# A change to a kernel

A Trainium2 kernel in Tile. Each change is traced through the code before it is run; then its result is given, and at the end why.

## The inputs

From the reference program:

~~~python
kernel_name = 'mk_conv_seq_d4_conv_nchw192_4d2840'
~~~

The reference program's inputs, by name, type and shape:

~~~text
x: float32 [4, 192, 64, 64]
L0_conv_gamma1: float32 [192]
L0_conv_beta1: float32 [192]
L0_conv_gamma2: float32 [192]
L0_conv_beta2: float32 [192]
L0_conv_temperature: float32 [6, 1, 1]
L0_conv_w_qkv: float32 [576, 192]
L0_conv_w_proj: float32 [192, 192]
L0_conv_w_p: float32 [18, 192, 3, 3]
L0_conv_b_p: float32 [18]
L0_conv_w_d: float32 [192, 192, 3, 3]
L0_conv_w_fc1: float32 [192, 768]
L0_conv_b_fc1: float32 [768]
L0_conv_w_fc2: float32 [768, 192]
L0_conv_b_fc2: float32 [192]
L1_conv_g_w: float32 [96, 192]
L1_conv_g_b: float32 [96]
L1_conv_theta_w: float32 [96, 192]
L1_conv_theta_b: float32 [96]
L1_conv_phi_w: float32 [96, 192]
L1_conv_phi_b: float32 [96]
L1_conv_W_w: float32 [192, 96]
L1_conv_W_b: float32 [192]
L2_conv_n1g: float32 [192]
L2_conv_n1b: float32 [192]
L2_conv_qkv_w: float32 [576, 192]
L2_conv_qkv_b: float32 [576]
L2_conv_temp: float32 [6, 1, 1]
L2_conv_rpb: float32 [225, 6]
L2_conv_proj_w: float32 [192, 192]
L2_conv_proj_b: float32 [192]
L2_conv_hft_w: float32 [192, 1, 3, 3]
L2_conv_hft_b: float32 [192]
L2_conv_n2g: float32 [192]
L2_conv_n2b: float32 [192]
L2_conv_fc1_w: float32 [768, 192]
L2_conv_fc1_b: float32 [768]
L2_conv_sgn_g: float32 [384]
L2_conv_sgn_b: float32 [384]
L2_conv_sg_w: float32 [384, 1, 3, 3]
L2_conv_sg_b: float32 [384]
L2_conv_fc2_w: float32 [192, 384]
L2_conv_fc2_b: float32 [192]
L3_conv_w1: float32 [48, 192]
L3_conv_gamma: float32 [48]
L3_conv_beta: float32 [48]
L3_conv_running_mean: float32 [48]
L3_conv_running_var: float32 [48]
L3_conv_w2: float32 [1728, 48]
L3_conv_b2: float32 [1728]
L3_conv_bias: float32 [192]
~~~

## The kernel

This version passes the check below. Parts that the changes do not touch are left out, as marked.

~~~python
from contextlib import ExitStack
import numpy as np
import concourse.bass as bass
import concourse.tile as tile
from concourse import mybir
from concourse.masks import make_identity
from concourse._compat import with_exitstack
F32 = mybir.dt.float32
I32 = mybir.dt.int32
AF = mybir.ActivationFunctionType
ALU = mybir.AluOpType
AX = mybir.AxisListType
PSUM = bass.MemoryType.PSUM
DRAM = bass.MemoryType.DRAM
B, C, H, W = 4, 192, 64, 64
HW = H * W
P = 96
NCH = 8
CN = HW // NCH
HEADS = 6
NEG = -1.0e30
WP = 66
NT = 33
XNW = WP * WP + 4
# ... lines 25 to 29 left out
QN, G, EXTRA = 256, 4, 2
NQ, NG = HW // QN, HW // 128 // G
WS, STRIDE, PAD = 8, 6, 3
NWIN = 11
SW = STRIDE * NWIN + 2
WG = 4
# ... lines 36 to 46 left out
GATE_PE, HFT_PE = (0, 1), (0, 1, 2, 3, 4)
@with_exitstack
def conv_seq_kernel(ctx: ExitStack, tc: tile.TileContext, a, out: bass.AP):
    nc = tc.nc
    big = ctx.enter_context(tc.tile_pool(name="big", bufs=2))
    wpool = ctx.enter_context(tc.tile_pool(name="weights", bufs=1))
    stats = ctx.enter_context(tc.tile_pool(name="stats", bufs=2))
    dram = ctx.enter_context(tc.tile_pool(name="tables", bufs=1, space=DRAM))
    def const(shape, name):
        return wpool.tile(shape, F32, tag=name, name=name)
    def load(name, shape, src):
        t = const(shape, name)
        nc.sync.dma_start(out=t, in_=src)
        return t
    n96 = sum(2 * n for _, n in _V96) + len(_V96_ONE)
    v96 = load("v96", [P, n96], a["v96"])
    V = {}
    at = 0
    for name, n in _V96:
        V[name] = v96[:, at : at + 2 * n].rearrange("p (k n) -> p k n", k=2)
        at += 2 * n
    for name in _V96_ONE:
        V[name] = v96[:, at : at + 1]
        at += 1
    n128 = sum(m * n for _, m, n in _V128)
    v128 = load("v128", [128, n128], a["v128"])
    at = 0
# ... lines 74 to 96 stand in the diff
        return t
    def thick(name, m, pool):
# ... lines 99 to 120 stand in the diff
    nc.sync.dma_start(out=qkvT[:P], in_=a["qkvT"].rearrange("(k p) n -> p k n", p=P))
    nc.sync.dma_start(out=qkvT[P : P + 1, 1, :], in_=a["qkvb"])
    bias = const([128, 3, 2, WS * WS], "bias")
    N1 = 2 * WS - 1
    with tc.tile_pool(name="rpb", bufs=1) as rp:
# ... lines 126 to 132 left out
        for e in range(HEADS):
            for ix in range(WS):
                rows = shifted[:, e, :].rearrange("p (r c) -> p r c", c=N1)[:, WS - 1 - ix : 2 * WS - 1 - ix, 0:WS]
# ... lines 136 to 166 left out
    def folded(name, gamma, beta, bias_):
        n = a[name].shape[1]
        to = dram.tile([P, 2, n], F32, tag=f"scaled_{name}", name=f"scaled_{name}")
        b2 = const([128, n // 128], f"bias_{name}")
        with tc.tile_pool(name="fold", bufs=1) as fp, tc.tile_pool(name="foldps", bufs=1, space=PSUM) as pp:
# ... lines 172 to 184 left out
    fc1_dram, fc1_bias = folded("fc1", V["l0_g2"], V["l0_b2"], V["l0_bfc1"])
    fc1b_dram, fc1b_bias = folded("fc1T", V["l2_n2g"], V["l2_n2b"], V["l2_fc1b"])
    with tc.tile_pool(name="foldq", bufs=1, space=PSUM) as pp:
# ... lines 188 to 198 left out
    def diagonals(name, w, m, taps, pool):
        p = w.shape[0]
        t = pool.tile([p, m, len(taps), p], F32, tag=f"diag_{name}", name=f"diag_{name}")
        for k in range(m):
            for j, tap in enumerate(taps):
                nc.gpsimd.tensor_scalar_mul(t[:, k, j, :], ident[:p, :p], w[:, k, tap : tap + 1])
        return t
    outb = const([P, 2], "outb")
    with tc.tile_pool(name="outb", bufs=1, space=PSUM) as pp:
# ... lines 208 to 212 left out
    with tc.tile_pool(name="zero", bufs=1) as zp:
        zero = zp.tile([128, 4 * C], F32, tag="zero", name="zero")
        nc.gpsimd.memset(zero, 0.0)
        for i in range(2):
            t = dram.tile([TROWS, 4 * C], F32, tag=f"table{i}", name=f"table{i}")
            first, last = 2 * WP + 2, WP + 1 + NT * 128
            nc.sync.dma_start(out=t[0:128], in_=zero)
            nc.sync.dma_start(out=t[128:first], in_=zero[: first - 128])
            nc.sync.dma_start(out=t[last : last + 128], in_=zero)
# ... lines 222 to 228 stand in the diff
        pv = ps.tile([128, 512], F32, tag=tag, name=f"pv_{name}", bufs=1)[:, 0:q]
        for k in range(m):
            for j in range(4):
# ... lines 232 to 236 left out
        nc.scalar.activation(r, pv, AF.Sqrt, bias=eps)
        nc.vector.reciprocal(r, r)
        return r
    def spread_quarters(r, n, p, ps, name):
        pb = ps.tile([128, 512], F32, tag="n", name=f"pb_{name}")[:p, :n]
# ... lines 242 to 252 stand in the diff
        yield
        r = inverse_deviation(sq, n, mean192, sb, ps, name, tag)
        yield
        pb = spread_quarters(r, n, P, ps, name)
        for k in range(2):
            of, to, r = d[:, k, :], dst[:, k] if rows else dst[:, k, :], pb
            if rows:
                of, r = (t.rearrange("p (r c) -> p r c", r=rows) for t in (of, r))
            if affine is None:
                nc.vector.tensor_tensor(to, of, r, ALU.mult)
# ... lines 263 to 274 stand in the diff
        idx = pool.tile([128, NT, 9], I32, name=f"idx_{b}", tag="idx")
        xn = big.tile([P, 2, XNW], F32, tag="x", name=f"xn_{b}")
        xnv = xn[:, :, 0 : WP * WP].rearrange("p k (r c) -> p k r c", r=WP)
        for k in range(2):
            nc.gpsimd.memset(xn[:, k, 0:MID], 0.0)
            nc.gpsimd.memset(xn[:, k, 65 * WP : XNW], 0.0)
            nc.gpsimd.memset(
                xn[:, k, 2 * WP - 1 : 65 * WP - 1].rearrange("p (r c) -> p r c", c=WP)[:, :, 0:2], 0.0
            )
            nc.gpsimd.memset(xnv[:, k, 64, 65:66], 0.0)
        with ExitStack() as s:
            sb = s.enter_context(tc.tile_pool(name="l0a", bufs=2))
            s1 = s.enter_context(tc.tile_pool(name="l0a1", bufs=1))
            ps = s.enter_context(tc.tile_pool(name="l0aps", bufs=2, space=PSUM))
            for i in range(NCH):
                xi = sb.tile([P, 2, CN], F32, tag="xi", name=f"xi_{b}_{i}")
                nc.sync.dma_start(out=xi, in_=given(b)[:, :, bass.ts(i, CN)])
                layer_norm(
# ... lines 293 to 298 stand in the diff
                for j in range(G):
                    t0 = (g * G + j) * 128 + MID
                    pt = ps.tile([128, C], F32, tag="tr", name=f"pt_{b}_{g}_{j}")
                    for k in range(2):
                        nc.tensor.transpose(pt[:, bass.ts(k, P)], xn[:, k, t0 : t0 + 128], ident[:P, :P])
                    nc.scalar.copy(tt[:, j, :], pt)
                for q in range(4):
                    e = g * G * 128 + (2 - q // 2) * WP + 2 - q % 2
# ... lines 307 to 342 left out
            nc.vector.tensor_scalar(pos, fr, -1.0, 1.0, ALU.mult, ALU.add)
            nc.vector.scalar_tensor_tensor(
                fl[:, :, 0:9], fl[:, :, 0:9], float(WP), fl[:, :, 9:18], ALU.mult, ALU.add
            )
            nc.vector.tensor_scalar(idx, fl[:, :, 0:9], float(MID), None, ALU.add)
        return pos, fr, idx
    def gather(b, s, at, m2):
# ... lines 350 to 355 stand in the diff
        hs = keep.tile([128, 15, C], F32, tag="hs", name=f"hs_{b}")
        count = 0
        for taps in TAPS:
            acc = [ps.tile([128, 512], F32, tag=f"h{h}", name=f"h{h}_{b}_{taps[0]}") for h in range(2)]
            for t in range(NT):
                e = t * 128 + MID
                xo = sb.tile([128, 2, C], F32, tag="xo", name=f"xo_{b}_{t}_{taps[0]}")
                if len(taps) == 2:
# ... lines 364 to 395 left out
        sb = s.enter_context(tc.tile_pool(name="l0c", bufs=1))
        pg = ps.tile([128, 512], F32, tag="h0", name=f"pg_{b}")[:P, 0 : 2 * C].rearrange("p (k o) -> p k o", k=2)
        for c in range(2):
            for m in range(14):
                rows = slice(0, 128 if m < 13 else 64)
# ... lines 401 to 405 left out
        ts = sb.tile([P, 2, C], F32, tag="ts", name=f"ts_{b}")
# ... lines 407 to 416 left out
        for c in range(2):
            pu = ps.tile([128, 512], F32, tag=f"h{c}", name=f"pu_{b}_{c}")[:P, 0 : 2 * C].rearrange("p (m c) -> p m c", m=2)
            for m, (w, split) in enumerate(((wkT, wk_long), (wvT, wv_long))):
                cols = bass.ts(c, P)
# ... lines 421 to 456 left out
        for h in range(2):
            nc.vector.tensor_scalar_mul(att[:, h, :], att[:, h, :], den[:, h : h + 1])
            pw = ps.tile([128, 512], F32, tag=f"h{h}", name=f"pw_{b}_{h}")[:P, 0:C]
            nc.tensor.matmul(pw, lhsT=att[:, h, :], rhs=wprojT[:, h, :], start=True, stop=True)
            nc.vector.tensor_scalar_mul(wc[:, h, :], pw, rv[:, h : h + 1])
            yield
        for k in range(2):
            pm = ps.tile([128, 512], F32, tag=f"h{k}", name=f"pm2_{b}_{k}")[:P, 0:C]
            for h in range(2):
                nc.tensor.matmul(
                    pm, lhsT=wv[:, h, bass.ts(k, P)], rhs=wc[:, h, :], start=h == 0, stop=h == 1
# ... lines 468 to 533 stand in the diff
            keep = s.enter_context(tc.tile_pool(name="l1", bufs=1))
            sb = s.enter_context(tc.tile_pool(name="l1a", bufs=2))
            ps = s.enter_context(tc.tile_pool(name="l1ps", bufs=2, space=PSUM))
            ps1 = s.enter_context(tc.tile_pool(name="l1ps1", bufs=1, space=PSUM))
            step = 0
            if beside is not None:
                beside = beside(s)
            sc = big.tile([128, NG, G, QN], F32, tag="x", name=f"sc_{b}")
            if beside is None:
                extra = NG
                se = big.tile([128, extra, G, QN], F32, tag="x", name=f"se_{b}")
            else:
                extra = EXTRA
                se = keep.tile([128, extra, G, QN], F32, name=f"se_{b}", tag="se")
            slots = [sc[:, g] for g in range(NG)] + [se[:, g] for g in range(extra)]
            xs, ths, tops = {}, {}, {}
            def slot(i, g):
# ... lines 551 to 557 stand in the diff
                ths[i] = sb.tile([P, QN], F32, tag="th", name=f"ths_{b}_{i}")
                nc.scalar.activation(ths[i], p, AF.Identity, bias=V["l1_thetab"])
            def score(i, g):
                p = ps.tile([128, G, QN], F32, tag="s", name=f"s_{b}_{i}_{g}")
                for t in range(G):
                    nc.tensor.matmul(p[:, t, :], lhsT=ph[:, bass.ts(G * g + t, 128)], rhs=ths[i], start=True, stop=True)
                to = slot(i, g)
                nc.scalar.copy(to, p)
# ... lines 566 to 588 left out
            def finish(i, y):
                rd = sb.tile([P + 1, QN], F32, tag="rd", name=f"rd_{b}_{i}")
                nc.vector.reciprocal(rd[P : P + 1, :], y[P : P + 1, :])
                pd = ps1.tile([P, QN], F32, tag="a", name=f"pd_{b}_{i}")
                nc.tensor.matmul(pd, lhsT=ones[P : P + 1, :P], rhs=rd[P : P + 1, :], start=True, stop=True)
                nc.vector.tensor_tensor(y[:P], y[:P], pd, ALU.mult)
                x = xs.pop(i)
                for h in range(2):
# ... lines 597 to 603 stand in the diff
                    i, g = divmod(k, NG)
                    if g == 0:
                        load(i)
# ... lines 607 to 634 left out
    def windows(b, oi, load_image):
        inside = slice(PAD, PAD + W)
        with ExitStack() as s:
            sb = s.enter_context(tc.tile_pool(name="l2a", bufs=2))
            s1 = s.enter_context(tc.tile_pool(name="l2a1", bufs=1))
            ps = s.enter_context(tc.tile_pool(name="l2aps", bufs=1, space=PSUM))
            ps2 = s.enter_context(tc.tile_pool(name="l2aps2", bufs=2, space=PSUM))
            sets = []
            for j in range(2):
                xs = s1.tile([P + 1, 2, WS, SW], F32, tag=f"xs{j}", name=f"xs{j}_{b}")
# ... lines 645 to 654 left out
            given, norms, xws, qws = {}, {}, {}, {}
            def new_rows(wr):
                top = STRIDE * wr - PAD
                r0, r1 = (PAD if wr == 0 else WS - STRIDE), min(WS, H - top)
                return r0, r1, top + r0
# ... lines 660 to 666 stand in the diff
                    norms[wr] = layer_norm_steps(
                        given.pop(wr), (r1 - r0) * W, sets[wr % 2][0][:P, :, r0:r1, inside], s1, ps, f"l2n1_{b}_{wr}",
                        rows=r1 - r0, tag="n", bufs=1,
                    )
                next(norms[wr], None)
            def shared(wr, i):
                to, of = sets[wr % 2][i], sets[1 - wr % 2][i]
                r1 = new_rows(wr)[1]
# ... lines 675 to 680 left out
            def project_rows(wr, h):
                xs, qs, ks = sets[wr % 2]
                r0, r1, _ = new_rows(wr)
                rows, n = slice(r0, r1), (r1 - r0) * W
# ... lines 685 to 708 left out
            def scores(wr, g):
                qw, ks = qws[wr], sets[wr % 2][2]
                p = ps.tile([128, 3, 512], F32, tag="s", name=f"s_{b}_{wr}_{g}")
                for w in range(WG):
                    of = min(WG * g + w, NWIN - 1)
                    for h in range(2):
                        for e in range(3):
                            rows = slice(32 * e, 32 * e + 32)
# ... lines 717 to 736 left out
                sums = sb.tile([128, WG // 2, HEADS], F32, tag="sums", name=f"es_{b}_{wr}_{g}")
# ... lines 738 to 783 left out
            def collect(wr):
# ... lines 785 to 789 left out
                if wr > 0:
                    prev = ots.pop(wr - 1)
                    for of in ((slice(0, P + HEADS), 0), (slice(0, P), 1)):
                        to = ot[of + (slice(0, WS - STRIDE),)]
                        nc.gpsimd.tensor_add(to, to, prev[of + (slice(STRIDE, WS),)])
            def ended(wr):
                top = STRIDE * wr - PAD
                last = top + STRIDE if wr < NWIN - 1 else H
# ... lines 798 to 810 left out
            def finish(wr, h):
                d0, d1, n, at = ended(wr)
# ... lines 813 to 822 left out
            load(0)
            load(1)
            with tc.manual_schedule():
                for wr in range(2):
                    for _ in range(3):
                        norm(wr)
                    shared(wr, 0)
                for h in range(2):
# ... lines 831 to 846 stand in the diff
                            if due is not None:
                                outputs(*due)
                                if g == 0 and pair == 0:
                                    collect(wr - 1)
                            due = ops
                            if g == 0 and wr + 1 < NWIN:
                                project_rows(wr + 1, pair)
                            if wr > 0 and g == 1 and pair == 0:
# ... lines 855 to 860 stand in the diff
                            for i in (1, 2):
                                shared(wr + 1, i)
                            queries(wr + 1)
                            inputs(wr + 1)
                        if g == 2 and wr + 2 < NWIN:
# ... lines 866 to 873 left out
    def strips(held):
        tiles = {}
        def get(i):
            if i not in tiles:
                t = tiles[i] = held[:, i % held.shape[1]]
                nc.gpsimd.memset(t[:, :, :, 0:1], 0.0)
                nc.gpsimd.memset(t[:, :, :, W + 1 : W + 2], 0.0)
                if i == 0:
                    nc.gpsimd.memset(t[:, :, 0, 1 : W + 1], 0.0)
                if i == NCH - 1:
                    nc.gpsimd.memset(t[:, :, 9, 1 : W + 1], 0.0)
            return tiles[i]
        def share(i):
            if i > 0:
                nc.gpsimd.tensor_copy(get(i - 1)[:, :, 9, 1 : W + 1], get(i)[:, :, 1, 1 : W + 1])
                nc.gpsimd.tensor_copy(get(i)[:, :, 0, 1 : W + 1], get(i - 1)[:, :, 8, 1 : W + 1])
        return get, share
    def depthwise(strip, w, k, diag, taps, acc, ps, name):
# ... lines 892 to 920 stand in the diff
                        )
                    nc.scalar.activation(pr[:, h, :], p, AF.Identity, bias=V["l2_projb"][:, h])
                sums = [pr.rearrange("p k n -> p (k n)").rearrange("p (r c) -> p r c", c=W)]
                for lev in range(3):
                    src = sums[-1]
                    nr, ncol = src.shape[1], src.shape[2]
                    pairs = src.rearrange("p (r e) c -> p e r c", e=2)
# ... lines 928 to 943 left out
                for k in range(2):
                    nc.scalar.activation(
                        t[:, k, 1:9, 1 : W + 1], pr[:, k, :].rearrange("p (r c) -> p r c", c=W), AF.Copy, scale=3.0
                    )
                    for e in range(2):
                        to = t[:, k, 1 + e : 9 : 2, 1 : W + 1].rearrange("p r (c f) -> p r c f", f=2)
                        mean = sums[1][:, 4 * k : 4 * k + 4, :]
                        nc.vector.tensor_tensor(to, to, mean.unsqueeze(3).to_broadcast([P, 4, 32, 2]), ALU.subtract)
                share(i)
# ... lines 953 to 984 stand in the diff
                        nc.tensor.matmul(
                            p, lhsT=fc1b[:, k, bass.ts(m, 128)], rhs=hn[:, k, :], start=k == 0, stop=k == 1
                        )
                    nc.scalar.activation(
                        (z1 if m < 3 else z2)[:, m % 3, :], p, AF.Gelu, bias=fc1b_bias[:, m : m + 1]
                    )
            def gate(i):
                z2 = z2s.pop(i)
# ... lines 993 to 1002 left out
                for m in range(3):
                    nc.scalar.activation(
                        t[:, m, 1:9, 1 : W + 1], z2[:, m, :].rearrange("p (r c) -> p r c", c=W), AF.Identity,
                        bias=V["l2_sgnb"][:, m], scale=V["l2_sgng"][:, m],
                    )
                share(i)
            def narrow(i):
                cols = bass.ts(i, CN)
# ... lines 1011 to 1017 stand in the diff
                for h in range(2):
                    p = ps.tile([128, CN], F32, tag="h", name=f"f2_{b}_{i}_{h}")[:P]
                    for m in range(3):
                        nc.tensor.matmul(p, lhsT=fc2b[:, m, bass.ts(h, P)], rhs=z1[:, m, :], start=m == 0, stop=m == 2)
                    nc.vector.scalar_tensor_tensor(
                        x[:, h, cols], p, V["l2_fc2b"][:, h], x[:, h, cols], ALU.add, ALU.add,
                        accum_out=sums[:, h, i : i + 1],
# ... lines 1025 to 1050 stand in the diff
            t = s1.tile([48, 2], F32, name=f"t_{b}", tag="t")
            nc.scalar.activation(t[:, 1:2], rvar, AF.Sqrt, bias=eps[:48])
            nc.vector.reciprocal(t[:, 1:2], t[:, 1:2])
# ... lines 1054 to 1060 stand in the diff
                        pw[:, h, tap : tap + 1], lhsT=w2T[:, tap, bass.ts(h, P)], rhs=t[:, 0:1], start=True, stop=True
                    )
            w = s1.tile([P, 2, 4], F32, name=f"w3_{b}", tag="w")
            nc.vector.tensor_tensor(w, pw, V["l3_b2"][:, :, 0:4], ALU.add)
            xv = x.rearrange("p k (r c) -> p k r c", c=W)
            dst = out[b].rearrange("(k p) h w -> p k (h w)", p=P)
            R = 16
            for i in range(H // R):
# ... lines 1069 to 1071 left out
                for k in range(2):
                    src = xv[:, k, R * i : R * i + R]
                    up = xv[:, k, R * i - 1 + a0 : R * i + R - 1]
                    nc.vector.tensor_scalar(
                        ov[:, k, :, 1:W], src[:, :, 0 : W - 1], w[:, k, 3:4], V["l3_bias"][:, k], ALU.mult, ALU.add
                    )
                    nc.vector.tensor_copy(ov[:, k, :, 0:1], V["l3_bias"][:, k].unsqueeze(1).to_broadcast([P, R, 1]))
                    for tap, to, of in (
                        (1, ov[:, k, a0:, :], up),
                        (0, ov[:, k, a0:, 1:W], up[:, :, 0 : W - 1]),
                        (2, ov[:, k, a0:, 0 : W - 1], up[:, :, 1:W]),
# ... lines 1083 to 1088 stand in the diff
            done = 0
            def go(step):
                nonlocal done
                upto = GATHER_STEPS + 1 if step is None else GATHER_STEPS * step // (NQ * NG)
                while done < upto:
                    done += 1
# ... lines 1095 to 1100 stand in the diff
        sb = s.enter_context(tc.tile_pool(name="l0first", bufs=1))
        m2 = stats.tile([P, 2, C], F32, tag="m2", name="m2_0")
# ... lines 1103 to 1131 stand in the diff
    return np.concatenate([v[0], v[1]], axis=1)
def _arrays(i):
    T = lambda v: np.ascontiguousarray(v.T)
    vec = {
        "l0_g1": i["L0_conv_gamma1"], "l0_b1": i["L0_conv_beta1"], "l0_g2": i["L0_conv_gamma2"],
        "l0_b2": i["L0_conv_beta2"], "l0_bfc2": i["L0_conv_b_fc2"],
# ... lines 1138 to 1151 left out
    tap = np.arange(9)
    p0 = np.concatenate(
# ... lines 1154 to 1191 left out
~~~

## The check

Each version is built for the chip and then run in the instruction-level simulator with its race detector on. The run must end, and the outputs must be finite and agree with the reference within bounds. A version can fail by a data race, a semaphore race, a deadlock, NaN or inf, wrong values, a read of memory that it has not written, or a refusal by the build. The simulator fills memory that was never written with NaN and refuses most reads of bytes that still belong to an earlier tile. Tile gives a tile its slot at its first write; tiles of one tag take their slots in the order in which the code first writes them, while other ready work may be reordered; a deadlock over slots is found when the kernel is built.

## Change 1, to the kernel above

~~~diff
--- before.py
+++ after.py
@@ -74,23 +74,8 @@
     for name, m, n in _V128:
         V[name] = v128[:, at : at + m * n].rearrange("p (m n) -> p m n", m=m)
         at += m * n
-    wp = const([P, 2, 9, 32], "wp")
-    nc.vector.memset(wp, 0.0)
-    for k in range(2):
-        nc.sync.dma_start(out=wp[:, k, :, 0:18], in_=a["wp"][P * k : P * k + P])
-    bp = const([128, 1], "bp")
-    nc.vector.memset(bp, 0.0)
-    for q in range(4):
-        nc.sync.dma_start(out=bp[32 * q : 32 * q + 18, :], in_=a["bp"])
-    p0 = load("p0", [128, NT, 18], a["p0"])
     def halves(name, pool=None):
-        n = a[name].shape[1]
-        src = a[name].rearrange("(k p) n -> p k n", p=P)
-        if pool is None:
-            return load(name, [P, 2, n], src)
-        t = pool.tile([P, 2, n], F32, tag=name, name=name)
-        nc.sync.dma_start(out=t, in_=src)
-        return t
+        return halves_of(name, a[name].rearrange("(k p) n -> p k n", p=P), pool or wpool)
     def halves_of(name, src, pool):
         t = pool.tile(list(src.shape), F32, tag=name, name=name)
         nc.sync.dma_start(out=t, in_=src)
@@ -99,22 +84,6 @@
         t = pool.tile([128, m, a[name].shape[1]], F32, tag=name, name=name)
         nc.sync.dma_start(out=t, in_=a[name].rearrange("(m p) n -> p m n", p=128))
         return t
-    wkT = halves("wkT")
-    def long(name):
-        n = a[name].shape[1]
-        lo, hi = const([128, n], f"{name}_lo"), const([128, n], f"{name}_hi")
-        nc.sync.dma_start(out=lo, in_=a[name][64:C])
-        nc.sync.dma_start(out=hi[64:128], in_=a[name][0:64])
-        return lo, hi
-    wk_long, wv_long = long("wkT"), long("wvT")
-    wd = const([128, 14, C], "wd")
-    nc.sync.dma_start(out=wd[:, 0:14:3, :], in_=a["wd"][0:128, 0:9:2, :])
-    nc.sync.dma_start(out=wd[0:64, 1:14:3, :], in_=a["wd"][128:C, 0:9:2, :])
-    nc.sync.dma_start(out=wd[64:128, 1:12:3, :], in_=a["wd"][0:64, 1:9:2, :])
-    nc.sync.dma_start(out=wd[:, 2:12:3, :], in_=a["wd"][64:C, 1:9:2, :])
-    wvT = halves("wvT")
-    wv = halves("wv")
-    wprojT = halves("wprojT")
     thetaT, phiT, gT = halves("thetaT"), halves("phiT"), halves("gT")
     wW = load("wW", [P, C], a["wW"])
     qkvT = const([P + 1, 2, 3 * C], "qkvT")
@@ -222,7 +191,7 @@
             nc.sync.dma_start(out=t[last + 128 : TROWS], in_=zero[: TROWS - last - 128])
             tables.append(t)
     xn_drams = [dram.tile([P, 2, XNW], F32, tag=f"xnd{i}", name=f"xnd{i}") for i in range(2)]
-    x_dram = dram.tile([P, 2, HW], F32, tag="xd", name="xd")
+    x_drams = [dram.tile([P, 2, HW], F32, tag=f"xd{i}", name=f"xd{i}") for i in range(2)]
     def inverse_deviation(sq, n, mean, sb, ps, name, tag):
         p, m, _ = sq.shape
         q = n // 4
@@ -242,11 +211,12 @@
         for j in range(4):
             nc.tensor.matmul(pb[:, bass.ts(j, n // 4)], lhsT=spread[:, j, :p], rhs=r, start=True, stop=True)
         return pb
-    def layer_norm_steps(src, n, dst, sb, ps, name, affine=None, rows=None, tag="v", bufs=2):
+    def layer_norm_steps(src, n, dst, sb, ps, name, affine=None, rows=None, tag="v", bufs=2, own=""):
         pm = ps.tile([128, 512], F32, tag="n", name=f"pm_{name}")[:P, :n]
         for k in range(2):
             nc.tensor.matmul(pm, lhsT=mean192, rhs=src[:, k, :], start=k == 0, stop=k == 1)
-        d = sb.tile([P, 2, 512], F32, tag="ln_d", name=f"d_{name}", bufs=bufs)[:, :, :n]
+        d = sb.tile([P, 2, 512], F32, tag=f"ln_d{own}", name=f"d_{name}", bufs=bufs)[:, :, :n]
+        dst = d if dst is None else dst
         nc.vector.tensor_tensor(d, src, pm.unsqueeze(1).to_broadcast([P, 2, n]), ALU.subtract)
         sq = sb.tile([P, 2, 512], F32, tag="ln_sq", name=f"sq_{name}")[:, :, :n]
         nc.scalar.activation(sq, d, AF.Square)
@@ -263,12 +233,17 @@
             else:
                 nc.vector.tensor_tensor(of, of, r, ALU.mult)
                 nc.scalar.activation(to, of, AF.Identity, bias=affine[1][:, k], scale=affine[0][:, k])
+        return dst
     def layer_norm(*args, **kw):
-        for _ in layer_norm_steps(*args, **kw):
-            pass
+        steps = layer_norm_steps(*args, **kw)
+        while True:
+            try:
+                next(steps)
+            except StopIteration as end:
+                return end.value
     def given(b):
         return a["x"][b].rearrange("(k p) h w -> p k (h w)", p=P)
-    def offsets(b, pool):
+    def offsets(b, pool, beside=None):
         table = tables[b % len(tables)]
         pos = pool.tile([128, NT, 18], F32, name=f"pos_{b}", tag="pos")
         fr = pool.tile([128, NT, 18], F32, name=f"fr_{b}", tag="fr")
@@ -293,6 +268,18 @@
                     xi, CN, xnv[:, :, 1 + 8 * i : 9 + 8 * i, 1:65], sb, ps, f"l0_{b}_{i}",
                     affine=(V["l0_g1"], V["l0_b1"]), rows=8,
                 )
+                if beside is not None:
+                    beside()
+            wp = s1.tile([P, 2, 9, 32], F32, tag="wp", name=f"wp_{b}")
+            nc.gpsimd.memset(wp, 0.0)
+            for k in range(2):
+                nc.sync.dma_start(out=wp[:, k, :, 0:18], in_=a["wp"][P * k : P * k + P])
+            bp = s1.tile([128, 1], F32, tag="bp", name=f"bp_{b}")
+            nc.gpsimd.memset(bp, 0.0)
+            for q in range(4):
+                nc.sync.dma_start(out=bp[32 * q : 32 * q + 18, :], in_=a["bp"])
+            p0 = s1.tile([128, NT, 18], F32, tag="p0", name=f"p0_{b}")
+            nc.sync.dma_start(out=p0, in_=a["p0"])
             G, T = 11, 3
             for g in range(NT // G):
                 tt = sb.tile([128, G, C], F32, tag="tt", name=f"tt_{b}_{g}")
@@ -350,6 +337,19 @@
         table = tables[b % len(tables)]
         pos, fr, idx = at
         keep = s.enter_context(tc.tile_pool(name="l0k", bufs=1))
+        wkT, wvT, wv, wprojT = (halves(n, keep) for n in ("wkT", "wvT", "wv", "wprojT"))
+        def long(name):
+            n = a[name].shape[1]
+            lo, hi = (keep.tile([128, n], F32, tag=f"{name}_{i}", name=f"{name}_{i}_{b}") for i in range(2))
+            nc.sync.dma_start(out=lo, in_=a[name][64:C])
+            nc.sync.dma_start(out=hi[64:128], in_=a[name][0:64])
+            return lo, hi
+        wk_long, wv_long = long("wkT"), long("wvT")
+        wd = keep.tile([128, 14, C], F32, tag="wd", name=f"wd_{b}")
+        nc.sync.dma_start(out=wd[:, 0:14:3, :], in_=a["wd"][0:128, 0:9:2, :])
+        nc.sync.dma_start(out=wd[0:64, 1:14:3, :], in_=a["wd"][128:C, 0:9:2, :])
+        nc.sync.dma_start(out=wd[64:128, 1:12:3, :], in_=a["wd"][0:64, 1:9:2, :])
+        nc.sync.dma_start(out=wd[:, 2:12:3, :], in_=a["wd"][64:C, 1:9:2, :])
         sb = s.enter_context(tc.tile_pool(name="l0b", bufs=3))
         ps = s.enter_context(tc.tile_pool(name="l0bps", bufs=1, space=PSUM))
         ring = big.tile([128, RING, 2, 2, C], F32, tag="x", name=f"ring_{b}")
@@ -468,66 +468,74 @@
                 )
             nc.scalar.copy(m2[:, k, :], pm)
             yield
-    def mlp0(b, m2, pool):
-        ph = pool.tile([P, HW], F32, name=f"ph_{b}", tag="ph")
-        gx = pool.tile([128, HW // 128, P + 1], F32, name=f"gx_{b}", tag="gx")
+    def mlp0(b, m2, pool, sb, ps):
+        fc1, fc2 = halves_of("fc1", fc1_dram, pool), thick("fc2", 6, pool)
+        xs, hns = {}, {}
+        def load(i):
+            x = pool.tile([P, 2, CN], F32, tag="x", name=f"xa_{b}_{i}", bufs=2)
+            nc.sync.dma_start(out=x, in_=given(b)[:, :, bass.ts(i, CN)])
+            xn = pool.tile([P, 2, 8, WP], F32, tag="xn", name=f"xb_{b}_{i}", bufs=2)
+            r = (1 + 8 * i) * WP
+            nc.sync.dma_start(out=xn.rearrange("p k r c -> p k (r c)"), in_=xn_drams[b % 2][:, :, r : r + 8 * WP])
+            xs[i] = x, xn
+        def attend(i):
+            x, xn = xs[i]
+            for h in range(2):
+                p = ps.tile([128, CN], F32, tag="h", name=f"o_{b}_{i}_{h}")[:P]
+                for k in range(2):
+                    nc.tensor.matmul(
+                        p.rearrange("p (r c) -> p r c", c=W), lhsT=m2[:, k, bass.ts(h, P)], rhs=xn[:, k, :, 1:65],
+                        start=k == 0, stop=k == 1,
+                    )
+                nc.vector.tensor_tensor(x[:, h, :], x[:, h, :], p, ALU.add)
+            hns[i] = layer_norm(x, CN, None, sb, ps, f"l0m_{b}_{i}", own="0")
+        load(0)
+        attend(0)
+        yield 6.0
+        for i in range(NCH):
+            x, _ = xs[i]
+            if i + 1 < NCH:
+                load(i + 1)
+                attend(i + 1)
+                yield 6.0
+            hn = hns.pop(i)
+            gl = pool.tile([128, 6, CN], F32, tag="gl", name=f"gl_{b}_{i}")
+            for m in range(6):
+                p = ps.tile([128, CN], F32, tag="h", name=f"h_{b}_{i}_{m}")
+                for k in range(2):
+                    nc.tensor.matmul(p, lhsT=fc1[:, k, bass.ts(m, 128)], rhs=hn[:, k, :], start=k == 0, stop=k == 1)
+                nc.scalar.activation(gl[:, m, :], p, AF.Gelu, bias=fc1_bias[:, m : m + 1])
+                if m == 2:
+                    yield 5.1
+            yield 5.1
+            for h in range(2):
+                p = ps.tile([128, CN], F32, tag="h", name=f"o2_{b}_{i}_{h}")[:P]
+                for m in range(6):
+                    nc.tensor.matmul(p, lhsT=fc2[:, m, bass.ts(h, P)], rhs=gl[:, m, :], start=m == 0, stop=m == 5)
+                nc.vector.scalar_tensor_tensor(x[:, h, :], p, V["l0_bfc2"][:, h], x[:, h, :], ALU.add, ALU.add)
+                if h == 0:
+                    yield 5.1
+            nc.sync.dma_start(out=x_drams[b % 2][:, :, bass.ts(i, CN)], in_=x)
+            del xs[i]
+            yield 5.1
+    def keys(b, ph, gx, sb, ps):
         nc.gpsimd.memset(gx[:, :, P : P + 1], 1.0)
-        with ExitStack() as s:
-            w = s.enter_context(tc.tile_pool(name="l0w", bufs=1))
-            sb = s.enter_context(tc.tile_pool(name="l0d", bufs=2))
-            ps = s.enter_context(tc.tile_pool(name="l0dps", bufs=2, space=PSUM))
-            fc1, fc2 = halves_of("fc1", fc1_dram, w), thick("fc2", 6, w)
-            gls = big.tile([128, 2, 6, CN], F32, tag="x", name=f"gl_{b}")
-            def before(i):
-                x = sb.tile([P, 2, CN], F32, tag="x", name=f"xa_{b}_{i}", bufs=3)
-                nc.sync.dma_start(out=x, in_=given(b)[:, :, bass.ts(i, CN)])
-                xn = sb.tile([P, 2, 8, WP], F32, tag="xn", name=f"xb_{b}_{i}")
-                r = (1 + 8 * i) * WP
-                nc.sync.dma_start(out=xn.rearrange("p k r c -> p k (r c)"), in_=xn_drams[b % 2][:, :, r : r + 8 * WP])
-                for h in range(2):
-                    p = ps.tile([P, 8, 64], F32, tag="o", name=f"o_{b}_{i}_{h}")
-                    for k in range(2):
-                        nc.tensor.matmul(
-                            p, lhsT=m2[:, k, bass.ts(h, P)], rhs=xn[:, k, :, 1:65], start=k == 0, stop=k == 1
-                        )
-                    nc.vector.tensor_tensor(x[:, h, :], x[:, h, :], p.rearrange("p r c -> p (r c)"), ALU.add)
-                hn = sb.tile([P, 2, CN], F32, tag="hn", name=f"hn_{b}_{i}")
-                layer_norm(x, CN, hn, sb, ps, f"l0m_{b}_{i}")
-                return x, hn
-            following = before(0)
-            for i in range(NCH):
-                cols = bass.ts(i, CN)
-                x, hn = following
-                if i + 1 < NCH:
-                    following = before(i + 1)
-                gl = gls[:, i % 2]
-                for m in range(6):
-                    p = ps.tile([128, CN], F32, tag="h", name=f"h_{b}_{i}_{m}", bufs=3)
-                    for k in range(2):
-                        nc.tensor.matmul(
-                            p, lhsT=fc1[:, k, bass.ts(m, 128)], rhs=hn[:, k, :], start=k == 0, stop=k == 1
-                        )
-                    nc.scalar.activation(gl[:, m, :], p, AF.Gelu, bias=fc1_bias[:, m : m + 1])
-                for h in range(2):
-                    p = ps.tile([P, 8, 64], F32, tag="o", name=f"o2_{b}_{i}_{h}").rearrange("p r c -> p (r c)")
-                    for m in range(6):
-                        nc.tensor.matmul(
-                            p, lhsT=fc2[:, m, bass.ts(h, P)], rhs=gl[:, m, :], start=m == 0, stop=m == 5
-                        )
-                    nc.vector.scalar_tensor_tensor(x[:, h, :], p, V["l0_bfc2"][:, h], x[:, h, :], ALU.add, ALU.add)
-                nc.sync.dma_start(out=x_dram[:, :, cols], in_=x)
-                p = ps.tile([P, CN], F32, tag="o", name=f"tp_{b}_{i}")
+        for i in range(NCH):
+            cols = bass.ts(i, CN)
+            x = sb.tile([P, 2, CN], F32, tag="x", name=f"xk_{b}_{i}")
+            nc.sync.dma_start(out=x, in_=x_drams[b % 2][:, :, cols])
+            p = ps.tile([128, CN], F32, tag="k", name=f"tp_{b}_{i}")[:P]
+            for k in range(2):
+                nc.tensor.matmul(p, lhsT=phiT[:, k, :], rhs=x[:, k, :], start=k == 0, stop=k == 1)
+            nc.scalar.activation(ph[:, cols], p, AF.Identity, bias=V["l1_phib"])
+            p = ps.tile([128, CN], F32, tag="k", name=f"g_{b}_{i}")[:, : 4 * P].rearrange("p (j c) -> p j c", j=4)
+            for j in range(4):
                 for k in range(2):
-                    nc.tensor.matmul(p, lhsT=phiT[:, k, :], rhs=x[:, k, :], start=k == 0, stop=k == 1)
-                nc.scalar.activation(ph[:, cols], p, AF.Identity, bias=V["l1_phib"])
-                p = ps.tile([128, 4, P], F32, tag="h", name=f"g_{b}_{i}", bufs=3)
-                for j in range(4):
-                    for k in range(2):
-                        nc.tensor.matmul(
-                            p[:, j, :], lhsT=x[:, k, bass.ts(j, 128)], rhs=gT[:, k, :], start=k == 0, stop=k == 1
-                        )
-                nc.vector.tensor_copy(gx[:, bass.ts(i, 4), 0:P], p)
-        return ph, gx
+                    nc.tensor.matmul(
+                        p[:, j, :], lhsT=x[:, k, bass.ts(j, 128)], rhs=gT[:, k, :], start=k == 0, stop=k == 1
+                    )
+            nc.vector.tensor_copy(gx[:, bass.ts(i, 4), 0:P], p)
+            yield
     def layer1(b, kv, beside):
         ph, gx = kv
         with ExitStack() as s:
@@ -551,7 +559,7 @@
                 return slots[(i * NG + g) % len(slots)]
             def load(i):
                 x = xs[i] = sb.tile([P, 2, QN], F32, tag="x", name=f"xc_{b}_{i}", bufs=4)
-                nc.sync.dma_start(out=x, in_=x_dram[:, :, bass.ts(i, QN)])
+                nc.sync.dma_start(out=x, in_=x_drams[b % 2][:, :, bass.ts(i, QN)])
                 p = ps1.tile([P, QN], F32, tag="a", name=f"th_{b}_{i}")
                 for k in range(2):
                     nc.tensor.matmul(p, lhsT=thetaT[:, k, :], rhs=x[:, k, :], start=k == 0, stop=k == 1)
@@ -597,7 +605,7 @@
                     p = ps1.tile([P, QN], F32, tag="a", name=f"wy_{b}_{i}_{h}")
                     nc.tensor.matmul(p, lhsT=wW[:, bass.ts(h, P)], rhs=y[:P], start=True, stop=True)
                     nc.vector.scalar_tensor_tensor(x[:, h, :], p, outb[:, h : h + 1], x[:, h, :], ALU.add, ALU.add)
-                nc.sync.dma_start(out=x_dram[:, :, bass.ts(i, QN)], in_=x)
+                nc.sync.dma_start(out=x_drams[b % 2][:, :, bass.ts(i, QN)], in_=x)
             mbs, ahead, ends = {}, len(slots), []
             def next_scores(k):
                 if k < NQ * NG:
@@ -660,7 +668,7 @@
             def load(wr):
                 r0, r1, at = new_rows(wr)
                 t = given[wr] = sb.tile([P, 2, 512], F32, tag="xr", name=f"xr_{b}_{wr}")[:, :, 0 : (r1 - r0) * W]
-                nc.sync.dma_start(out=t, in_=x_dram[:, :, at * W : (at + r1 - r0) * W])
+                nc.sync.dma_start(out=t, in_=x_drams[b % 2][:, :, at * W : (at + r1 - r0) * W])
             def norm(wr):
                 r0, r1, _ = new_rows(wr)
                 if wr not in norms:
@@ -831,16 +839,19 @@
                     project_rows(0, h)
                 queries(0)
                 inputs(0)
+                load(2)
                 ex = exponentials(0, 0, scores(0, 0))
                 due = None
                 for wr in range(NWIN):
                     for g in range(groups):
                         nxt = (wr, g + 1) if g + 1 < groups else (wr + 1, 0)
+                        if wr + 2 < NWIN and g == 0:
+                            norm(wr + 2)
                         if nxt[0] < NWIN:
                             sc = scores(*nxt)
-                        if wr + 2 < NWIN:
-                            if g == 0:
-                                load(wr + 2)
+                        if wr + 3 < NWIN and g == 1:
+                            load(wr + 3)
+                        if wr + 2 < NWIN and g == 2:
                             norm(wr + 2)
                         for pair in range(WG // 2):
                             ops = turned(wr, g, pair, ex)
@@ -855,6 +866,8 @@
                                 inverses(wr - 1)
                             if wr > 0 and g == 2:
                                 finish(wr - 1, pair)
+                        if wr + 2 < NWIN and g == 1:
+                            norm(wr + 2)
                         if nxt[0] < NWIN:
                             ex = exponentials(*nxt, sc)
                         if g == 0 and wr + 1 < NWIN:
@@ -892,29 +905,34 @@
         parts = strip.shape[0]
         def src(tap):
             return strip[:, k, tap // 3 : tap // 3 + 8, tap % 3 : tap % 3 + W]
-        p = ps.tile([128, CN], F32, tag="t", name=name)[:parts]
-        for j, tap in enumerate(taps):
-            nc.tensor.matmul(p, lhsT=diag[:, k, j, :], rhs=src(tap), start=j == 0, stop=j == len(taps) - 1)
-        p, to = (t.rearrange("p (r c) -> p r c", c=W) for t in (p, acc))
-        last = p
+        to = acc.rearrange("p (r c) -> p r c", c=W)
+        last = None
+        if taps:
+            p = ps.tile([128, CN], F32, tag="t", name=name)[:parts]
+            for j, tap in enumerate(taps):
+                nc.tensor.matmul(p, lhsT=diag[:, k, j, :], rhs=src(tap), start=j == 0, stop=j == len(taps) - 1)
+            last = p.rearrange("p (r c) -> p r c", c=W)
         for tap in range(9):
-            if tap not in taps:
+            if tap in taps:
+                continue
+            if last is None:
+                nc.vector.tensor_scalar_mul(to, src(tap), w[:, k, tap : tap + 1])
+            else:
                 nc.vector.scalar_tensor_tensor(to, src(tap), w[:, k, tap : tap + 1], last, ALU.mult, ALU.add)
-                last = to
-    def project(b, x, oi):
+            last = to
+    def project(b, x, oi, ps, taps):
         with ExitStack() as s:
             sb = s.enter_context(tc.tile_pool(name="l2b", bufs=2))
-            ps = s.enter_context(tc.tile_pool(name="l2bps", bufs=2, space=PSUM))
             s1 = s.enter_context(tc.tile_pool(name="l2b1", bufs=1))
             projT = halves("projT", s1)
-            hft_diag = diagonals("hft", V["l2_hftw"], 2, HFT_PE, s1)
+            hft_diag = diagonals("hft", V["l2_hftw"], 2, taps, s1) if taps else None
             get, share = strips(s1.tile([P, 3, 2, 10, W + 2], F32, tag="hft", name=f"hft_{b}"))
             prs = {}
             def first(i):
                 pr = sb.tile([P, 2, CN], F32, tag="pr", name=f"pr_{b}_{i}", bufs=3)
                 prs[i] = pr
                 for h in range(2):
-                    p = ps.tile([P, CN], F32, tag="p", name=f"pp_{b}_{i}_{h}")
+                    p = ps.tile([128, CN], F32, tag="h", name=f"pp_{b}_{i}_{h}")[:P]
                     for k in range(2):
                         nc.tensor.matmul(
                             p, lhsT=projT[:, k, bass.ts(h, P)], rhs=oi[:, k, bass.ts(i, CN)], start=k == 0, stop=k == 1
@@ -953,32 +971,31 @@
             def second(i):
                 acc = sb.tile([P, 2, CN], F32, tag="acc", name=f"ha_{b}_{i}")
                 for k in range(2):
-                    depthwise(get(i), V["l2_hftw"], k, hft_diag, HFT_PE, acc[:, k, :], ps, f"ht_{b}_{i}_{k}")
+                    depthwise(get(i), V["l2_hftw"], k, hft_diag, taps, acc[:, k, :], ps, f"ht_{b}_{i}_{k}")
                     nc.scalar.activation(acc[:, k, :], acc[:, k, :], AF.Sigmoid, bias=V["l2_hftb"][:, k])
                 cols = bass.ts(i, CN)
                 nc.vector.tensor_tensor(acc, acc, prs.pop(i), ALU.mult)
                 nc.vector.tensor_tensor(x[:, :, cols], x[:, :, cols], acc, ALU.add)
             for i in range(NCH):
                 first(i)
+                yield 4.0
                 if i > 0:
                     second(i - 1)
+                    yield 11.0
             second(NCH - 1)
-    def mlp(b, x, sums):
+            yield 11.0
+    def mlp(b, x, sums, sb, ps, taps):
         with ExitStack() as s:
-            sb = s.enter_context(tc.tile_pool(name="l2c", bufs=2))
             s1 = s.enter_context(tc.tile_pool(name="l2c1", bufs=1))
-            ps = s.enter_context(tc.tile_pool(name="l2cps", bufs=2, space=PSUM))
             fc1b, fc2b = halves_of("fc1T", fc1b_dram, s1), thick("fc2T", 3, s1)
-            gate_diag = diagonals("gate", V["l2_sgw"], 3, GATE_PE, s1)
+            gate_diag = diagonals("gate", V["l2_sgw"], 3, taps, s1) if taps else None
             get, share = strips(big.tile([128, 4, 3, 10, W + 2], F32, tag="x", name=f"gate_{b}"))
             z1s, z2s = {}, {}
             def norm(i):
-                hn = sb.tile([P, 2, CN], F32, tag="hn", name=f"hn2_{b}_{i}")
-                layer_norm(x[:, :, bass.ts(i, CN)], CN, hn, sb, ps, f"l2n2_{b}_{i}")
-                return hn
+                return layer_norm(x[:, :, bass.ts(i, CN)], CN, None, sb, ps, f"l2n2_{b}_{i}")
             def widen(i, hn):
-                z1 = z1s[i] = sb.tile([128, 3, CN], F32, tag="z1", name=f"z1_{b}_{i}", bufs=3)
-                z2 = z2s[i] = sb.tile([128, 3, CN], F32, tag="z2", name=f"z2_{b}_{i}")
+                z1 = z1s[i] = s1.tile([128, 3, CN], F32, tag="z1", name=f"z1_{b}_{i}", bufs=2)
+                z2 = z2s[i] = s1.tile([128, 3, CN], F32, tag="z2", name=f"z2_{b}_{i}", bufs=2)
                 for m in (3, 4, 5, 0, 1, 2):
                     p = ps.tile([128, CN], F32, tag="h", name=f"h2_{b}_{i}_{m}")
                     for k in range(2):
@@ -1011,7 +1028,7 @@
                 z1 = z1s.pop(i)
                 for m in range(3):
                     acc = s1.tile([128, CN], F32, tag="acc", name=f"ga_{b}_{i}_{m}", bufs=2)
-                    depthwise(get(i), V["l2_sgw"], m, gate_diag, GATE_PE, acc, ps, f"gt_{b}_{i}_{m}")
+                    depthwise(get(i), V["l2_sgw"], m, gate_diag, taps, acc, ps, f"gt_{b}_{i}_{m}")
                     nc.vector.scalar_tensor_tensor(
                         z1[:, m, :], acc, V["l2_sgb"][:, m], z1[:, m, :], ALU.add, ALU.mult
                     )
@@ -1025,26 +1042,28 @@
                     )
             hn = norm(0)
             for i in range(NCH + 2):
+                if i > 1:
+                    narrow(i - 2)
+                    yield 18.0
                 if i < NCH:
                     widen(i, hn)
+                    yield -10.0
                 if i + 1 < NCH:
                     hn = norm(i + 1)
                 if i < NCH:
                     gate(i)
-                if i > 1:
-                    narrow(i - 2)
-    def layer3(b, x, sums):
+                    yield 1.0
+    def layer3(b, x, sums, ps):
         with ExitStack() as s:
             sb = s.enter_context(tc.tile_pool(name="l3", bufs=2))
             s1 = s.enter_context(tc.tile_pool(name="l31", bufs=1))
-            ps = s.enter_context(tc.tile_pool(name="l3ps", bufs=1, space=PSUM))
             w1T = halves("w1T", s1)
             w2T = s1.tile([48, 4, C], F32, tag="w2T", name=f"w2T_{b}")
             nc.sync.dma_start(out=w2T, in_=a["w2T"][:, 0:4, :])
             mean = s1.tile([P, 2], F32, name=f"mean_{b}", tag="mean")
             nc.vector.tensor_reduce(mean, sums, AX.X, ALU.add)
             nc.vector.tensor_scalar_mul(mean, mean, 1.0 / HW)
-            p = ps.tile([48, 1], F32, tag="t", name=f"pt_{b}")
+            p = ps.tile([128, CN], F32, tag="h", name=f"pt_{b}")[:48, 0:1]
             for k in range(2):
                 nc.tensor.matmul(p, lhsT=w1T[:, k, :], rhs=mean[:, k : k + 1], start=k == 0, stop=k == 1)
             gamma, beta, rmean, rvar = (v48[:, i : i + 1] for i in range(4))
@@ -1054,7 +1073,7 @@
             nc.vector.tensor_tensor(t[:, 0:1], p, rmean, ALU.subtract)
             nc.vector.tensor_scalar(t[:, 0:1], t[:, 0:1], gamma, t[:, 1:2], ALU.mult, ALU.mult)
             nc.vector.tensor_scalar(t[:, 0:1], t[:, 0:1], beta, 0.0, ALU.add, ALU.max)
-            pw = ps.tile([P, 2, 4], F32, tag="w", name=f"pw3_{b}")
+            pw = ps.tile([128, CN], F32, tag="h", name=f"pw3_{b}")[:P, 0:8].rearrange("p (h t) -> p h t", h=2)
             for h in range(2):
                 for tap in range(4):
                     nc.tensor.matmul(
@@ -1083,6 +1102,29 @@
                     ):
                         nc.vector.scalar_tensor_tensor(to, of, w[:, k, tap : tap + 1], to, ALU.mult, ALU.add)
                 nc.sync.dma_start(out=dst[:, :, bass.ts(i, R * W)], in_=o)
+                yield 10.0
+    def rest(b, x, oi, sums, m2):
+        with ExitStack() as s:
+            alone = m2 is None
+            sb = s.enter_context(tc.tile_pool(name="norms", bufs=1))
+            ps = s.enter_context(tc.tile_pool(name="restps", bufs=2, space=PSUM))
+            wide = s.enter_context(tc.tile_pool(name="restps2", bufs=3 if alone else 5, space=PSUM))
+            psums = Psums({"n": ps, "v": ps, "t": ps, "h": wide})
+            other = iter(())
+            if not alone:
+                other = mlp0(b + 1, m2, s.enter_context(tc.tile_pool(name="l0d", bufs=1)), sb, psums)
+            credit = 0.0
+            def main():
+                yield from project(b, x, oi.pop(), psums, HFT_PE if alone else ())
+                yield from mlp(b, x, sums, sb, psums, GATE_PE if alone else ())
+                yield from layer3(b, x, sums, psums)
+            for part in main():
+                credit += part
+                while credit > 0:
+                    took = next(other, None)
+                    credit = credit - took if took else 0.0
+            for _ in other:
+                pass
     def weave(b, at, m2):
         def begin(s):
             parts = gather(b, s, at, m2)
@@ -1095,6 +1137,11 @@
                     next(parts, None)
             return go
         return begin
+    class Psums:
+        def __init__(self, pools):
+            self.pools = pools
+        def tile(self, *args, tag, **kw):
+            return self.pools[tag].tile(*args, tag=tag, **kw)
     begun = ExitStack()
     second = begun.enter_context(tc.tile_pool(name="l0second", bufs=1))
     with ExitStack() as s:
@@ -1103,29 +1150,43 @@
         for _ in gather(0, s, offsets(0, sb), m2):
             pass
         at = offsets(1, second)
+    with ExitStack() as s:
+        sb, pool = (s.enter_context(tc.tile_pool(name=n, bufs=1)) for n in ("norms0", "l0d0"))
+        ps = s.enter_context(tc.tile_pool(name="l0dps", bufs=2, space=PSUM))
+        wide = s.enter_context(tc.tile_pool(name="l0dps2", bufs=5, space=PSUM))
+        for _ in mlp0(0, m2, pool, sb, Psums({"n": ps, "v": ps, "h": wide})):
+            pass
     for b in range(B):
         with ExitStack() as s:
             sb = s.enter_context(tc.tile_pool(name="l1x", bufs=1))
-            kv = mlp0(b, m2, sb)
-            beside = None
+            ph = sb.tile([P, HW], F32, name=f"ph_{b}", tag="ph")
+            gx = sb.tile([128, HW // 128, P + 1], F32, name=f"gx_{b}", tag="gx")
+            beside, m2 = None, None
             if b + 1 < B:
-                if b > 0:
-                    at = offsets(b + 1, sb)
                 m2 = stats.tile([P, 2, C], F32, tag="m2", name=f"m2_{b + 1}")
+            with ExitStack() as s2:
+                making = keys(
+                    b, ph, gx, s2.enter_context(tc.tile_pool(name="l1k", bufs=2)),
+                    s2.enter_context(tc.tile_pool(name="l1kps", bufs=2, space=PSUM)),
+                )
+                if 0 < b < B - 1:
+                    at = offsets(b + 1, sb, lambda: next(making, None))
+                for _ in making:
+                    pass
+            if b + 1 < B:
                 beside = weave(b + 1, at, m2)
-            layer1(b, kv, beside)
+            layer1(b, (ph, gx), beside)
         begun.close()
         sums = stats.tile([P, 2, NCH], F32, tag="sums", name=f"sums_{b}")
         x = big.tile([P, 2, HW], F32, tag="x", name=f"x_{b}")
         def load_image():
             for q in range(NCH):
-                nc.sync.dma_start(out=x[:, :, bass.ts(q, CN)], in_=x_dram[:, :, bass.ts(q, CN)])
+                nc.sync.dma_start(out=x[:, :, bass.ts(q, CN)], in_=x_drams[b % 2][:, :, bass.ts(q, CN)])
         oi = big.tile([P, 2, HW], F32, tag="x", name=f"oi_{b}")
         windows(b, oi, load_image)
-        project(b, x, oi)
+        held = [oi]
         del oi
-        mlp(b, x, sums)
-        layer3(b, x, sums)
+        rest(b, x, held, sums, m2)
         del x
 def _halves(v):
     v = v.reshape(2, P, -1)
~~~

### Trace

**Step 1. Hunks in order.**
- `wp`, `bp`, `p0`, `wkT`, `wvT`, `wv`, `wprojT`, `long` and `wd` leave `wpool`. `halves` now calls `halves_of(..., pool or wpool)`.
- `x_dram` becomes `x_drams[0..1]`, one DRAM tag each.
- `layer_norm_steps` gains `own` and a `dst is None` case that normalises `d` in place and returns it. `layer_norm` returns the generator's value.
- `offsets` calls `beside()` per chunk and loads `wp`, `bp`, `p0` into `s1`. `gather` loads its weights into `keep`.
- `mlp0` becomes a generator without `big`. `keys` makes `ph` and `gx` from `x_drams`.
- `windows` moves `load` and two of the three `norm` steps.
- `depthwise` takes empty taps. `project`, `mlp` and `layer3` yield. `rest` interleaves them with `mlp0(b + 1)` through `Psums`.
- The main loop is rearranged.

**Step 2. Do the moved constants exist before they are read?** `halves` names `halves_of`, which is defined before the first call, `thetaT, phiT, gT = halves(...)`. In `gather` the four halves, both long pairs and `wd` are loaded before anything else. For `wd`, slots 1, 4, 7, 10 get rows 0:64 and rows 64:128. Slot 13 gets only rows 0:64, and the reader uses `slice(0, 128 if m < 13 else 64)`, so no unwritten half is read there. `hi` is filled on partitions 64:128 only, as before; its reader's lines are left out. `wp` is fully zeroed, then columns 0:18 are filled. `bp` is zeroed as well. Every load has its own tag in the pool, so none waits for another's slot.

**Step 3. `dst=None`.** `d` is [96, 2, n], and `tensor_tensor(to, of, r, ALU.mult)` has `to` equal to `of`, with `r` in PSUM. That is one PSUM input on the Vector engine, which the Trainium skill's PSUM page allows, and an exact in-place elementwise product rather than a shifted overlap. `sq` has read `d` earlier, and Tile orders that write after the read. The `while True` loop returns `end.value`, which is `dst`. The windows caller passes a real `dst` and uses `next(..., None)`; the new return does it no harm.

**Step 4. Slots of the returned `d`.** In `mlp0`, tag `ln_d0` has two slots. `attend(0)` takes the first; trip 0 runs `attend(1)` and takes the second. Trip 1 runs `attend(2)` while the local `hn` still names chunk 0's tile. Could that block? The last accesses of `hn_0` are the fc1 matmuls of trip 0, written earlier in the code, and Tile's release depends on accessors, so `d_2` can start after them. The last trip, 7, allocates nothing. In `mlp`, tag `ln_d` holds `hn_i` (read by `widen(i)`) and then `norm(i+1)`; two suffice. `ln_sq` has one slot shared by both streams, but `layer_norm` runs to its end without yielding outward, so its use is never split.

**Step 5. Other `mlp0` slots.** `x` has two: chunk i and i+1. `load(2)` in trip 1 needs chunk 0's slot, whose last access is the store to `x_drams` in trip 0. `gl` has one: its next activation waits for the fc2 matmuls of the previous trip, which come earlier. No cycle appears.

**Step 6. PSUM banks.** In `rest`, `mlp0` and `keys` each tile is [128, 512] fp32, one bank. In `rest`, not alone: `n` 2, `v` 1 (`bufs=1` passes through `**kw`), `h` 5, no `t` because taps are empty: 8. Alone: 2 + 1 + 2 + 3 = 8. `mlp0(0)`: 2 + 1 + 5 = 8. `keys` alone: 2. `keys` beside `offsets` for b = 1 and 2: 2 plus `n` 2, `v` 1, `tr` 2 is 7. The further PSUM tags of `offsets`, if any, are in left-out lines; one more bank fits, two do not. This remains open.

**Step 7. DRAM across images.** `mlp0(1)` in `rest(0)` writes `x_drams[1]`, while image 0 is read from `x_drams[0]` by `load_image`. `keys(1)` then reads `x_drams[1]`, fully written because `for _ in other` drains the generator. `xn_drams[1]` is written by `offsets(1, second)` before the loop; `offsets(2)` at b = 1 writes `xn_drams[0]`, whose reader `mlp0(0)` is long past. At b = 3 `m2` is None and `other` is empty. Tile tracks these dependencies; the values are the right image's.

**Step 8. Windows under `manual_schedule`.** `load(0)`, `load(1)`, then `load(2)` after both norms: two `xr` slots hold. At wr = 0: step one of `norm(2)` at g = 0, `load(3)` at g = 1, step two after the pairs at g = 1, step three at g = 2 before `shared(wr + 2, ...)`'s place. The generator has two yields, so three calls finish it. At wr = 7, `load(10)`; at wr = 8, `norm(10)`; nothing later. The single `n` bank is released inside each step: `pm` by the subtraction, `pv` by the square root, `pb` by the products. `ln_d` has one slot and only one norm is open.

**Step 9. `mlp` order and strips.** Trip i runs `narrow(i - 2)` before `widen(i)` and `gate(i)`. So z1 holds i-1 and i: two slots. Does strip i-2 have its row 9? `share(i - 1)` ran in `gate(i - 1)` one trip earlier. Trip 9 runs `narrow(7)`, whose row 9 is the memset for `NCH - 1`. Four strip slots are enough.

**Step 10. Empty taps.** The first tap writes `to` by `tensor_scalar_mul`; the other eight add onto `last = to`. All nine are applied once, and `diag` None is never indexed.

**Step 11. `big`.** `x` and `oi` fill both slots; the gate strips need `oi` gone. `held` is popped into `project`, whose matmuls are the last accesses of `oi` and are written before `mlp` starts. `mlp0` no longer uses `big`, so the interleaving cannot hold a third tile there.

**Step 12. Layer 3 in tag `h`.** `pw` takes eight single-matmul columns in one bank. A later `start=True` clears only bits, not data, per the Trainium skill's PSUM page, and no column accumulates. `pt` finishes its two matmuls first.

**Step 13. Credit and space.** An exhausted `other` gives None and credit 0.0, so the loop ends. For `project` beside `mlp0`, roughly 70 KiB of `big`, 21 of norms, 39 of `l0d` and 42 of `project` make 172 KiB, before constants that have shrunk. The total cannot be formed exactly.

**Step 14. Weighing.** No ordering, value or slot fault was found. The riskiest new access is `keys` and the next `mlp0` sharing `x_drams`; it is closed by the `b % 2` index and `for _ in other`. The remaining doubt is a build refusal for PSUM or SBUF space in `offsets` beside `keys`. The forecast is a pass.

Verdict before the run: it passes the check (chance of passing: 80 in 100).

### Result

The version passed the check. It also gave the right result on a Trainium2 chip.

## Why change 1 passed

A near version deadlocked:

~~~text
DeadlockException: Deadlock detected!
Tile xn_2_18015 (needed by I-18016, InstMemset from kernel.py::254) is waiting for a slot of tag 'x' of pool 'big' (bufs=2); all of that tag's slots are held by gate_0_16632, x_0_11660.
Tile xa_1_6_17168 (needed by I-17169, InstDMACopy from kernel.py::476) is waiting for a slot of tag 'x' of pool 'l0d' (bufs=2); all of that tag's slots are held by xa_1_4_16407, xa_1_5_16572.
Tile d_l2n2_0_0_16636 (needed by I-16637, InstTensorTensor from kernel.py::220) is waiting for a slot of tag 'ln_d' of pool 'norms' (bufs=2); all of that tag's slots are held by d_l0m_1_4_16422, d_l0m_1_5_16587.
[cut]
~~~

From that version to this one:

~~~diff
--- before.py
+++ after.py
@@ -212,9 +212,9 @@
             nc.tensor.matmul(pb[:, bass.ts(j, n // 4)], lhsT=spread[:, j, :p], rhs=r, start=True, stop=True)
         return pb
-    def layer_norm_steps(src, n, dst, sb, ps, name, affine=None, rows=None, tag="v", bufs=2):
+    def layer_norm_steps(src, n, dst, sb, ps, name, affine=None, rows=None, tag="v", bufs=2, own=""):
         pm = ps.tile([128, 512], F32, tag="n", name=f"pm_{name}")[:P, :n]
         for k in range(2):
             nc.tensor.matmul(pm, lhsT=mean192, rhs=src[:, k, :], start=k == 0, stop=k == 1)
-        d = sb.tile([P, 2, 512], F32, tag="ln_d", name=f"d_{name}", bufs=bufs)[:, :, :n]
+        d = sb.tile([P, 2, 512], F32, tag=f"ln_d{own}", name=f"d_{name}", bufs=bufs)[:, :, :n]
         dst = d if dst is None else dst
         nc.vector.tensor_tensor(d, src, pm.unsqueeze(1).to_broadcast([P, 2, n]), ALU.subtract)
@@ -489,5 +489,5 @@
                     )
                 nc.vector.tensor_tensor(x[:, h, :], x[:, h, :], p, ALU.add)
-            hns[i] = layer_norm(x, CN, None, sb, ps, f"l0m_{b}_{i}")
+            hns[i] = layer_norm(x, CN, None, sb, ps, f"l0m_{b}_{i}", own="0")
         load(0)
         attend(0)
~~~

The place most likely to break is `rest`, where `mlp0(b + 1)` keeps a normalised tile across a `yield` while `mlp` takes tiles from the same pool `norms`.

In the near version both used tag `ln_d`, two slots. `attend(i + 1)` takes its tile before the fc1 matmuls read `hns.pop(i)`, and a `yield 5.1` at `m == 2` splits those matmuls. `project` yields 120 in all; the yields of `mlp0` add up to 117.6 after `attend(5)` and to 122.7 at that split of chunk 4, so `mlp` starts there. The message agrees: `d_l0m_1_4_16422` and `d_l0m_1_5_16587` hold both slots, and `d_l2n2_0_0_16636`, the tile of `hn = norm(0)`, waits. The first slot to free does so only after chunk 4's fc1 matmuls for m = 3 to 5, written later.

The closing link is likely PSUM tag `h`: `widen(0)` writes its six `h` tiles in code order before those of m = 3 to 5 of chunk 4's fc1, and they need that waiting norm. The cut message does not name this link. The waits for `xa_1_6_17168` and `xn_2_18015` likely follow.

In this version `own="0"` makes mlp0's tag `ln_d0`, so in tag `ln_d` `norm(0)` waits on no tile of `mlp0`. The `n` and `v` banks and `ln_sq` are shared safely, since `layer_norm` finishes before the caller yields.

That first writes of a tag go in code order comes from the checker's statement; that a slot is released only after the tile's last access is Tile's rule, used in step 4, and the held slots in the message agree with it.

The trace in hindsight. The forecast was right. Step 4 decided it: it counted two slots for `ln_d0` and two for `ln_d`, and saw that `ln_sq` is never split by a yield. It never asked what a shared `ln_d` would do, nor followed the order of tag `h` between the two streams, so the real risk was closed only in passing; step 14 named `x_drams` instead. Steps 6 and 13 left the PSUM and SBUF totals open; the pass settles that both fit. Step 7's writer of `xn_drams` stands in left-out lines, and step 11 counted on the slot of `oi` after its last accesses in `project`; the message shows `gate_0_16632` holding a slot in the near version, so the strips did get one there.

To carry over. When two generators are interleaved over one pool, list each tile held across a `yield`; if the other stream takes the same tag, check whether the holder's last reader, written later, queues behind that stream in another shared tag such as a PSUM one.
